# A change to a kernel

A Trainium2 kernel in raw Bass. Each change is traced through the code before it is run; then its result is given, and at the end why.

## The inputs

From the reference program:

~~~python
kernel_name = 'mk_perceiver_d4_seqx_r4_0a58b2'
~~~

The reference program's inputs, by name, type and shape:

~~~text
x: float32 [1, 128, 256]
ctx_768: float32 [1, 12544, 192]
mask_BxS2_bf1: bool [1, 12544]
L0_xattn_Wq: float32 [256, 256]
L0_xattn_Wk: float32 [192, 256]
L0_xattn_Wv: float32 [192, 256]
L0_xattn_Wo: float32 [256, 256]
L0_attn_W_qkv: float32 [768, 256]
L0_attn_b_qkv: float32 [768]
L0_attn_W_out: float32 [256, 256]
L0_attn_b_out: float32 [256]
L0_attn_W_gate: float32 [256, 256]
L0_attn_b_gate: float32 [256]
L0_attn_scale_gain: float32 [11, 16]
L0_attn_W_qscale: float32 [11, 16]
L0_attn_identity_bypass: float32 [16]
L0_ffn_gate_w: float32 [8, 256]
L0_ffn_w_gate: float32 [8, 1024, 256]
L0_ffn_w_up: float32 [8, 1024, 256]
L0_ffn_w_down: float32 [8, 256, 1024]
L1_xattn_Wq: float32 [256, 256]
L1_xattn_bq: float32 [256]
L1_xattn_Wk: float32 [192, 256]
L1_xattn_bk: float32 [256]
L1_xattn_Wv: float32 [192, 256]
L1_xattn_bv: float32 [256]
L1_xattn_Wo: float32 [256, 256]
L1_xattn_bo: float32 [256]
L1_attn_w_qkv: float32 [256, 768]
L1_attn_wo: float32 [256, 256]
L1_attn_lambda_q1: float32 [16]
L1_attn_lambda_q2: float32 [16]
L1_attn_lambda_k1: float32 [16]
L1_attn_lambda_k2: float32 [16]
L1_attn_norm_w: float32 [16, 16]
L1_ffn_router_w: float32 [8, 256]
L1_ffn_w1: float32 [8, 1024, 256]
L1_ffn_b1: float32 [8, 1024]
L1_ffn_w2: float32 [8, 256, 1024]
L1_ffn_b2: float32 [8, 256]
L2_xattn_Wq: float32 [256, 256]
L2_xattn_bq: float32 [256]
L2_xattn_Wk: float32 [192, 256]
L2_xattn_bk: float32 [256]
L2_xattn_Wv: float32 [192, 256]
L2_xattn_bv: float32 [256]
L2_xattn_Wo: float32 [256, 256]
L2_xattn_bo: float32 [256]
L2_attn_wq: float32 [256, 256]
L2_attn_wk: float32 [256, 256]
L2_attn_wv: float32 [256, 256]
L2_attn_wo: float32 [256, 256]
L2_ffn_Ws: float32 [256, 8]
L2_ffn_bs: float32 [8]
L2_ffn_W1: float32 [8, 256, 1024]
L2_ffn_b1: float32 [8, 1024]
L2_ffn_W2: float32 [8, 1024, 256]
L2_ffn_b2: float32 [8, 256]
L3_xattn_Wq: float32 [256, 1024]
L3_xattn_Wk: float32 [192, 1024]
L3_xattn_Wv: float32 [192, 1024]
L3_xattn_Wo: float32 [1024, 256]
L3_xattn_bo: float32 [256]
L3_xattn_q_down: float32 [256, 32]
L3_xattn_q_up: float32 [32, 1024]
L3_xattn_q_alpha: float32 [1]
L3_xattn_k_down: float32 [192, 32]
L3_xattn_k_up: float32 [32, 1024]
L3_xattn_k_alpha: float32 [1]
L3_xattn_v_down: float32 [192, 32]
L3_xattn_v_up: float32 [32, 1024]
L3_xattn_v_alpha: float32 [1]
L3_xattn_o_down: float32 [1024, 32]
L3_xattn_o_up: float32 [32, 256]
L3_xattn_o_alpha: float32 [1]
L3_xattn_Wk_ipa: float32 [192, 1024]
L3_xattn_Wv_ipa: float32 [192, 1024]
L3_attn_w_q: float32 [16, 64, 256]
L3_attn_w_k: float32 [16, 64, 256]
L3_attn_w_v: float32 [16, 64, 256]
L3_attn_w_o: float32 [1024, 256]
L3_ffn_Wg: float32 [256, 8]
L3_ffn_W1: float32 [8, 256, 1024]
L3_ffn_b1: float32 [8, 1024]
L3_ffn_W2: float32 [8, 1024, 256]
L3_ffn_b2: float32 [8, 256]
L3_ffn_Ws1: float32 [256, 1024]
L3_ffn_bs1: float32 [1024]
L3_ffn_Ws2: float32 [1024, 256]
L3_ffn_bs2: float32 [256]
~~~

## The kernel

This version passes the check below. Parts that the changes do not touch are left out, as marked.

~~~python
from contextlib import ExitStack
import numpy as np
import concourse.bass as bass
from concourse import mybir
F32 = mybir.dt.float32
BF16 = mybir.dt.bfloat16
F32R = mybir.dt.float32r
U8 = mybir.dt.uint8
U32 = mybir.dt.uint32
I32 = mybir.dt.int32
ALU = mybir.AluOpType
ACT = mybir.ActivationFunctionType
AX = mybir.AxisListType
T = 128
D = 256
DG = D // 128
H = 16
HD = D // H
C = 192
C1 = C - 128
NK = 12544
CH = 1792
NCH = NK // CH
TPC = CH // 128
# ... lines 25 to 27 left out
VW = HD + 1
SEG = 6 * HD
# ... lines 30 to 32 left out
class Stage:
    def __init__(self, nc, ctx, tag):
        self.nc, self.ctx, self.tag, self.sems = nc, ctx, tag, {}
    def sem(self, name):
        if name not in self.sems:
            self.sems[name] = self.nc.alloc_semaphore(f"{self.tag}_{name}")
        return self.sems[name]
    def sb(self, name, shape, dt=F32):
        return self.ctx.enter_context(self.nc.sbuf_tensor(f"{self.tag}_{name}", shape, dt))
# ... lines 42 to 51 left out
def at_least(eng, sem, value):
    if isinstance(value, int) and value <= 0:
        return
    eng.wait_ge(sem, value)
# ... lines 56 to 62 left out
def dram(ap, offset, pattern):
    return bass.AP(ap.tensor, offset, pattern)
def bank(g, n, lo=0, hi=BANK):
    return g.ps[:, n * BANK + lo:n * BANK + hi]
# ... lines 67 to 83 left out
        last = pe.transpose(bank(g, 7, k * 128, k * 128 + 128), g.xn[:, k * 128:k * 128 + 128], g.ident)
# ... lines 85 to 87 left out
        st = Stage(nc, ctx, "setup")
# ... lines 89 to 117 left out
def project_context(nc, g, a):
    NL = 3
    W = CH // 2
# ... lines 121 to 124 left out
    with ExitStack() as ctx:
        st = Stage(nc, ctx, "proj")
        sem, written = st.sem, g.drain.sem
        mask8, maskf = st.sb("mask8", [128, NK // 128], U8), st.sb("maskf", [128, NK // 128])
        some = st.sb("some", [128, 1])
        drop, drop_bf = st.sb("drop", [128, NK // 128]), st.sb("drop_bf", [128, NK // 128], BF16)
# ... lines 131 to 147 left out
        qparts = spare[:, DG * D + 2 * D:DG * D + 2 * D + 3 * D // 2].bitcast(BF16).rearrange("p (i n) -> p i n", i=3)
# ... lines 149 to 163 left out
        def _(sp):
            def load(i):
# ... lines 166 to 168 left out
                sp.dma_start(raw_a[i % 2][:], a["ctxT"][0:128, keys]).then_inc(sem(f"ctx{i % 2}"), 16)
                for copy in range(2):
                    sp.dma_start(raw_b[i % 2][copy * C1:copy * C1 + C1, :], a["ctxT"][128:C, keys])\
                      .then_inc(sem(f"ctx{i % 2}"), 16)
            def load_weights(l, w, name, landed):
                cols = slice(l * D, l * D + D)
                sp.dma_start(w_a[:, w, cols], a[f"L{l}_xattn_{name}"][0:128, :]).then_inc(landed, 16)
                for copy in range(2):
                    sp.dma_start(w_b[copy * C1:copy * C1 + C1, w, cols], a[f"L{l}_xattn_{name}"][128:C, :])\
                      .then_inc(landed, 16)
            def store_parts(u):
# ... lines 180 to 182 left out
                dst = dram(g.key_parts, ((l * 3) * D + k * 128) * NK + i * W, [[NK, 128], [D * NK, 3], [1, W]])
                sp.dma_start(dst, parts[u % RING][:]).then_inc(written(f"parts_out{u % RING}"), 16)
# ... lines 185 to 188 left out
            for l in range(1, NL):
                for k in range(DG):
                    sp.dma_start(bk[:, l, k:k + 1], dram(a[f"L{l}_xattn_bk"], 128 * k, [[1, 128], [1, 1]]))\
# ... lines 192 to 196 left out
            sp.dma_start(dram(g.mask_row, 0, [[NK // 128, 128], [1, NK // 128]]), drop_bf[:])\
# ... lines 198 to 206 left out
        def _(pe):
            def key_tile(i, n):
# ... lines 209 to 211 left out
                for j, (w, x) in enumerate(((wh_a, high_a), (wh_a, low_a), (wl_a, high_a), (wh_b, both_b), (wl_b, both_b))):
# ... lines 213 to 216 left out
            def value_tile(i, t):
# ... lines 218 to 220 left out
                for j, (x, w) in enumerate(((high_a, wh_a), (high_a, wl_a), (low_a, wh_a), (both_b, wh_b), (both_b, wl_b))):
# ... lines 222 to 234 left out
            for k in range(DG):
                for j in range(DG):
                    last = pe.matmul(bank(g, 4, k * T, k * T + T), wq[:, j, k * 128:k * 128 + 128],
                                     g.xnT[:, j, :], start=(j == 0), stop=(j == DG - 1), skip_group_check=True)
# ... lines 239 to 256 left out
        def _(act):
# ... lines 258 to 263 left out
            def middle(u):
                act.wait_ge(sem("rest"), u + 1)
                act.copy(parts[u % RING][:, 1, :], rest[u % 2][:]).then_inc(sem("middle"), 1)
# ... lines 267 to 274 left out
            def round_key_weights(l):
                cols = slice(l * D, l * D + D)
                act.wait_ge(sem(f"key_weights{l}"), KEY_LOADS[l])
                act.copy(wh_a[:, 0, cols], w_a[:, 0, cols]).then_inc(sem("key_weights_rounded"), 1)
                act.copy(wh_b[:, 0, cols], w_b[:, 0, cols]).then_inc(sem("key_weights_rounded"), 1)
            def round_value_weights():
                act.wait_ge(sem("value_weights"), 16 * 3 * NL)
                act.copy(wh_a[:, 1, :], w_a[:, 1, :]).then_inc(sem("value_weights_rounded"), 1)
                act.copy(wh_b[:, 1, :], w_b[:, 1, :]).then_inc(sem("value_weights_rounded"), 1)
            def store_values(c, l):
                act.wait_ge(sem("values"), TPC * (c + 1))
                dst = dram(g.values, l * g.layer_values + c * 128 * H * TPC * VW,
                           [[H * TPC * VW, 128], [1, H * TPC * VW]])
                src = values[c % 2][:, l * H:l * H + H, :, :].rearrange("p h t e -> p (h t e)")
                act.dma_start(dst, src).then_inc(written(f"values_out{l}_{c % 2}"), 16)
            act.dma_start(mask8[:], a["mask"].rearrange("(p n) -> p n", p=128)).then_inc(sem("mask"), 16)
            act.dma_start(w_a[:, 0, 0:D], a["L0_xattn_Wk"][0:128, :]).then_inc(sem("key_weights0"), 16)
            for copy in range(2):
                act.dma_start(w_b[copy * C1:copy * C1 + C1, 0, 0:D], a["L0_xattn_Wk"][128:C, :])\
# ... lines 294 to 305 left out
            act.wait_ge(sem("qparts"), 1)
            act.dma_start(dram(g.query_parts, 0, [[T, 128], [D * T, 3], [128 * T, DG], [1, T]]),
                          qparts.rearrange("p i (k t) -> p i k t", k=DG)).then_inc(written("query_out"), 16)
# ... lines 309 to 321 left out
        def _(dve):
# ... lines 323 to 349 left out
            def split_query():
                link(dve.tensor_copy(qparts[:, 0, :], q))
                link(dve.tensor_tensor(qrest, q, qparts[:, 0, :], ALU.subtract))
                link(dve.tensor_copy(qparts[:, 1, :], qrest))
                dve.tensor_tensor(qparts[:, 2, :], qrest, qparts[:, 1, :], ALU.subtract).then_inc(sem("qparts"), 1)
# ... lines 355 to 406 left out
        def _(pool):
            norm_gpsimd(pool, g, st)
            for l in range(1, NL):
                cols = slice(l * D, l * D + D)
                for i, (w, high, low) in enumerate(((w_a, wh_a, wl_a), (w_b, wh_b, wl_b))):
# ... lines 412 to 420 left out
    return pool.tensor_tensor(out, in_, g.zeros[:, 0:in_.shape[1]], ALU.add)
def streamed_cross_attention(layer):
    masked, biased = layer == 0, layer > 0
    prepares = layer == 2
    FLOOR = -1e20 if masked else -3.4e38
    FIRST = 1 if masked else 0
# ... lines 427 to 433 stand in the diff
    RING = DEEP * NCH
    LEAD = 9
    NU = H * NCH
    GROUP = 4
    NG = NU * TPC // GROUP
    HELD = 4 * TPC
# ... lines 440 to 446 left out
    def stage(nc, g, a):
        with ExitStack() as ctx:
            st = Stage(nc, ctx, name)
            sem = st.sem
            if masked:
                st.adopt(g.drain)
            if not masked:
# ... lines 454 to 459 stand in the diff
            tops = st.sb("tops", [T, 2, 2 * NCH + 1])
            maxrest = st.sb("maxrest", [T, 1])
            maxparts = [st.sb(f"maxparts{i}", [T, 32], BF16) for i in range(2)]
            max_rows = [st.sb(f"max_rows{i}", [T, 32], BF16) for i in range(2)]
            q_stack = st.sb("q_stack", [128, H, T], BF16)
            keys = st.sb("keys", [128, RING, CH], BF16)
# ... lines 466 to 480 left out
            if prepares:
                n3 = "L3_xattn_"
                k_up, v_up = probs[0:RANK, 0:ID], probs[0:RANK, ID:2 * ID]
                k_downT, v_downT = probs[0:RANK, 2 * ID:2 * ID + C], probs[0:RANK, 2 * ID + C:2 * ID + 2 * C]
                at = 2 * ID + 2 * C
                wk_ipa_a, wv_ipa_a = probs[:, at:at + ID], probs[:, at + ID:at + 2 * ID]
                at += 2 * ID
                wk_ipa_b, wv_ipa_b = probs[0:C1, at:at + ID], probs[0:C1, at + ID:at + 2 * ID]
                at += 2 * ID
                ipa_a, ipa_b = probs[:, at:at + IPA], probs[0:C1, at + IPA:at + 2 * IPA]
                at += 2 * IPA
                rep_a, rep_b = probs[:, at:at + H * IPA], probs[0:C1, at + H * IPA:at + 2 * H * IPA]
            def stack_rows(eng, row):
                src = dram(g.query_parts, QUERY_ROWS[row] * D * T, [[T, HD], [HD * T, H], [1, T]])
                eng.dma_start(q_stack[row:SEG:6, :, :], src).then_inc(sem("stack"), 16)
            def ones_rows(eng, slot, n, landed):
                eng.dma_start(keys[P1:P2, slot:slot + n, :], dram(g.ones_row, 0, [[0, 3], [0, n], [1, CH]]))\
                   .then_inc(landed, 16)
            def mask_rows(eng, slot, landed):
                eng.dma_start(keys[SEG:P1, slot:slot + NCH, :],
                              dram(g.mask_row, 0, [[NK, 1], [CH, NCH], [1, CH]])).then_inc(landed, 16)
# ... lines 502 to 507 left out
            def fill_values(eng, h, c, n):
                slot = h % DEEP * NCH + c
                src = dram(g.values, layer * g.layer_values + (c * 128 * H + h) * TPC * VW,
                           [[H * TPC * VW, 128], [128 * H * TPC * VW, n], [1, TPC * VW]])
                eng.dma_start(values[:, slot:slot + n, :, :].rearrange("p n t e -> p n (t e)"), src)\
                   .then_inc(sem(f"values{h % DEEP}_{c}"), 16)
            @block.sync
            def _(sp):
                def fill_keys(h, c, n):
                    slot, landed = h % DEEP * NCH + c, sem(f"fill{h % DEEP}_{c}" if h > 1 else f"first{h}_{c}")
                    for row, part in enumerate(KEY_ROWS):
                        src = dram(g.key_parts, ((layer * 3 + part) * D + h * HD) * NK + c * CH,
                                   [[NK, HD], [1, n * CH]])
                        dst = keys[row:SEG:6, slot:slot + n, :].rearrange("p n k -> p (n k)")
                        sp.dma_start(dst, src).then_inc(landed, 16)
                if masked:
# ... lines 524 to 533 left out
                    ones_rows(sp, 2 * NCH, NCH, sem("late_rows"))
                    mask_rows(sp, 2 * NCH, sem("late_rows"))
                else:
                    for c, n in PAIRS:
                        fill_keys(0, c, n)
                    for c, n in PAIRS:
# ... lines 540 to 545 stand in the diff
                            if h >= DEEP:
                                sp.wait_ge(sem("scores"), -(-((h - DEEP) * NCH + c + n) * TPC // GROUP))
                            fill_keys(h, c, n)
                        if h > DEEP:
                            sp.wait_ge(sem("sums"), (h - 1 - DEEP) * NCH + c + n)
                        fill_values(sp, h - 1, c, n)
            @block.tensor
            def _(pe):
                if not masked:
# ... lines 555 to 563 left out
                if prepares:
                    pe.wait_ge(sem("low_rank"), 16 * 7)
                    for i in range(IG):
                        pe.matmul(bank(g, 4 + i // 2, i % 2 * C, i % 2 * C + C), k_up[:, i * 128:i * 128 + 128], k_downT,
                                  start=True, stop=True, skip_group_check=True).then_inc(sem("wk_in_psum"), 1)
                    for j in range(2):
                        cols = slice(j * BANK, j * BANK + BANK)
                        pe.matmul(bank(g, j), v_downT[:, 0:128], v_up[:, cols], start=True, stop=True)
# ... lines 572 to 586 stand in the diff
                        last = pe.matmul(top_slot(n)[:, s, :], q_stack[0:P1, h, :],
                                         keys[0:P1, v % RING, key:key + WIN // 2], start=True, stop=True)
                    last.then_inc(sem("top"), 1)
                def scores(k):
                    h = (k * GROUP + GROUP - 1) // (NCH * TPC)
                    pe.wait_ge(sem("shifted"), 4 * (h + 1))
                    if k == 0:
                        pe.wait_ge(sem("key_rows"), 16)
                        if prepares:
                            pe.wait_ge(sem("v_ipa"), 2)
                    at_least(pe, sem("probs"), k - 2)
                    for i in range(GROUP):
                        tile = k * GROUP + i
                        u, key = tile // TPC, tile % TPC * 128
                        last = pe.matmul(score_bank(k)[:, i * 128:i * 128 + 128], keys[0:P2, u % RING, key:key + 128],
                                         q_stack[0:P2, u // NCH, :], start=True, stop=True, skip_group_check=True)
                    last.then_inc(sem("scores"), 1)
                def sums(u):
# ... lines 605 to 613 left out
                    for t in range(first, end):
                        row, at = 32 * (t % 4), (h * NCH * TPC + t) % HELD * 128
                        last = pe.matmul(sum_bank[row:row + VW, :], values[:, (h * NCH + t // TPC) % RING, t % TPC, :],
                                         probs[:, at:at + 128], start=(t < 4), stop=(t >= NCH * TPC - 4),
                                         skip_group_check=True)
                    last.then_inc(sem("sums"), 1)
                def gather(heads):
                    for h in heads:
                        pe.wait_ge(sem("tiles"), h + 1)
                        pe.matmul(gathered[:, h * VW:h * VW + VW], tiles[:, h, :], g.sel[:, 0:VW],
# ... lines 624 to 630 stand in the diff
                        last = pe.matmul(out, wk_ipa_b[:, cols], ipa_b, start=False, stop=True, skip_group_check=True)
                    last.then_inc(sem("k_ipa_in_psum"), 1)
                def ipa_values(j):
                    pe.wait_ge(sem("rep"), 2)
                    cols, out = slice(j * BANK, j * BANK + BANK), bank(g, 5 + j)[0:H * IPA, :]
                    pe.matmul(out, rep_a, wv_ipa_a[:, cols], start=True, stop=False)
                    pe.matmul(out, rep_b, wv_ipa_b[:, cols], start=False, stop=True).then_inc(sem("v_ipa_in_psum"), 1)
                for u in range(-LEAD, NU + 2):
                    v, k = u + LEAD, (u * TPC + GROUP // 2) // GROUP
                    ahead, now = v < NU, 0 <= u < NU
                    if prepares and u == -5:
                        ipa_keys()
                    if prepares and u in (-4, -3):
# ... lines 644 to 646 left out
                        scores(k + 1)
                    if ahead:
                        top(v, 0)
                    if now:
                        scores(k + 2)
                    if ahead:
# ... lines 653 to 658 stand in the diff
                    if 1 <= u <= NU:
                        sums(u - 1)
# ... lines 661 to 668 stand in the diff
                            act.dma_start(dst, a[n3 + name3]).then_inc(sem("low_rank"), 16)
# ... lines 670 to 681 stand in the diff
                        mask_rows(act, p * NCH, sem("mask_rows"))
                    act.wait_ge(sem("stack_zero"), 1)
                    act.dma_start(q_stack[SEG:P1, :, :],
                                  g.ones_bf[0:1, :].unsqueeze(1).to_broadcast([1, H, T]))\
# ... lines 686 to 700 stand in the diff
                        act.wait_ge(sem("v_ipa_in_psum"), j + 1)
                        act.copy(g.v_ipa[:, j * BANK:j * BANK + BANK], bank(g, 5 + j)[0:H * IPA, :])\
                           .then_inc(sem("v_ipa"), 1)
                if masked:
                    for l in range(1, 3):
                        dst = dram(g.values, l * g.layer_values + (NCH - 1) * 128 * H * TPC * VW,
                                   [[H * TPC * VW, 128], [1, H * TPC * VW]])
                        src = g.held[:, l * H:l * H + H, :, :].rearrange("p h t e -> p (h t e)")
                        act.dma_start(dst, src).then_inc(g.drain.sem(f"values_out{l}_0"), 16)
# ... lines 710 to 714 left out
                def copy_tiles(h):
                    act.wait_ge(sem("sums"), NCH * (h + 1))
                    act.copy(tiles[:, h, :], sum_bank).then_inc(sem("tiles"), 1)
# ... lines 718 to 727 left out
                if masked:
                    for l in range(1, 3):
                        values_drained(act, l, (0,))
            @block.gpsimd
            def _(pool):
                link = chain(pool, sem("pool_step"))
# ... lines 734 to 739 stand in the diff
                for i in range(2):
                    link(pool.memset(maxparts[i][:], 1.0))
                def split(h):
                    pool.wait_ge(sem("negmax"), h + 1)
                    at_least(pool, sem("turned"), h - 1)
                    m, n, parts = neg_all[:, h:h + 1], 3 * h, maxparts[h % 2][:, FIRST:FIRST + 3]
# ... lines 746 to 754 left out
                def place(h):
                    pool.wait_ge(sem("turned"), h + 1)
                    for i in range(4):
                        pool.tensor_copy(q_stack[96:100, h, 32 * i:32 * i + 32], max_rows[h % 2][32 * i:32 * i + 4, :])\
                            .then_inc(sem("shifted"), 1)
                        pool.wait_ge(sem("shifted"), 4 * h + i + 1)
                def mask_values():
                    v = g.v_ipa.rearrange("p (h d) -> p h d", h=H)
                    pool.wait_ge(sem("v_ipa"), 2)
                    link(pool.affine_select(out=v, in_=v, compare_op=ALU.is_ge, fill=0.0, base=0,
                                            pattern=[[-IPA, H], [0, DH3]], channel_multiplier=1))
                    link(pool.affine_select(out=v, in_=v, compare_op=ALU.is_ge, fill=0.0, base=IPA - 1,
                                            pattern=[[IPA, H], [0, DH3]], channel_multiplier=-1))
                if prepares:
                    pool.wait_ge(sem("ipa_loads"), 16 * 6)
                    for out, in_, parts in ((rep_a, ipa_a, 128), (rep_b, ipa_b, C1)):
                        pool.tensor_copy(out.rearrange("p (h j) -> p h j", j=IPA),
                                         in_.unsqueeze(1).to_broadcast([parts, H, IPA])).then_inc(sem("rep"), 1)
                for h in range(H):
                    split(h)
                    place(h)
                    if prepares and h == 0:
                        mask_values()
            @block.vector
            def _(dve):
                link = chain(dve, sem("dve_step"))
                if not masked:
# ... lines 782 to 787 left out
                    link(dve.tensor_copy(qparts[:, 0], q[:]))
                    link(dve.tensor_tensor(qrest[:, 0], q[:], qparts[:, 0], ALU.subtract))
                    link(dve.tensor_copy(qparts[:, 1], qrest[:, 0]))
                    dve.tensor_tensor(qparts[:, 2], qrest[:, 0], qparts[:, 1], ALU.subtract).then_inc(sem("qparts"), 1)
                if prepares:
# ... lines 793 to 795 left out
                    for i in range(0, IG, 2):
                        dve.wait_ge(sem("wk_in_psum"), i + 2)
                        wk = g.wkT[:, i:i + 2, :].rearrange("p i c -> p (i c)")
                        dve.scalar_tensor_tensor(out=wk, in0=bank(g, 4 + i // 2, 0, 2 * C), scalar=g.alpha3[:, 1:2], in1=wk,
                                                 op0=ALU.mult, op1=ALU.add).then_inc(sem("wk"), 1)
# ... lines 801 to 834 left out
def stacked_cross_attention(layer, clamped=False):
    masked, biased = layer == 0, layer > 0
    FLOOR = -CLAMP if clamped else -1e20 if masked else -3.4e38
    P1 = SEG + 4 if masked else SEG
    P2 = SEG + 4 if masked else SEG + 3
    name = f"L{layer}_xattn"
    LOADS = 5 if masked else 4
    STACK = 16 * (7 if masked else 6)
    AHEAD = 2
    def stage(nc, g, a):
        with ExitStack() as ctx:
# ... lines 846 to 850 left out
            qparts = st.sb("qparts", [128, 3, DG, T], BF16)
# ... lines 852 to 870 left out
            if masked:
                mask8, maskf = st.sb("mask8", [128, NK // 128], U8), st.sb("maskf", [128, NK // 128])
                some, any_key = st.sb("some", [128, 1]), st.sb("any_key", [128, 1])
                drop, drop_bf = st.sb("drop", [128, NK // 128]), st.sb("drop_bf", [128, NK // 128], BF16)
# ... lines 875 to 882 left out
            def _(sp):
                def fill(c, h):
                    for part, at, copies in ((0, 0, 3), (1, 3, 2), (2, 5, 1)):
                        src = dram(g.key_parts, ((layer * 3 + part) * D + h * HD) * NK + c * CH,
                                   [[NK, HD], [0, copies], [1, CH]])
                        sp.dma_start(keys[at * HD:(at + copies) * HD, h, :], src).then_inc(sem(f"head{h}"), 16)
                    if masked:
                        sp.dma_start(keys[SEG + 3:SEG + 4, h, :], dram(g.mask_row, c * CH, [[CH, 1], [1, CH]]))\
                          .then_inc(sem(f"head{h}"), 16)
                    src = dram(g.values, layer * g.layer_values + (c * (128 * H) + h) * (TPC * VW),
                               [[H * TPC * VW, 128], [1, TPC * VW]])
                    sp.dma_start(values[:, h, :, :].rearrange("p t e -> p (t e)"), src)\
                      .then_inc(sem(f"head{h}"), 16)
                sp.dma_start(wq[:], a[f"{name}_Wq"].rearrange("(k p) n -> p k n", p=128)).then_inc(sem("wq"), 16)
                if biased:
                    for k in range(DG):
                        sp.dma_start(bq[:, k:k + 1], dram(a[f"{name}_bq"], 128 * k, [[1, 128], [1, 1]]))\
                          .then_inc(sem("wq"), 16)
                if masked:
                    sp.dma_start(mask8[:], a["mask"].rearrange("(p n) -> p n", p=128)).then_inc(sem("mask"), 16)
                    sp.wait_ge(sem("drop"), 1)
                    sp.dma_start(dram(g.mask_row, 0, [[NK // 128, 128], [1, NK // 128]]), drop_bf[:])\
                      .then_inc(sem("mask"), 16)
                    sp.wait_ge(sem("mask"), 32)
                sp.dma_start(keys[SEG:SEG + 3, :, :].rearrange("p h (n t) -> p (h n) t", t=128),
# ... lines 908 to 911 left out
                sp.wait_ge(sem("qparts"), 1)
                for part in range(3):
                    sp.dma_start(dram(g.query_parts, part * D * T, [[T, 128], [128 * T, DG], [1, T]]),
                                 qparts[:, part, :, :]).then_inc(sem("qparts_out"), 16)
                sp.wait_ge(sem("qparts_out"), 48)
                for at, copies in ((0, 3), (3, 2), (5, 1)):
                    for part in range(copies):
                        src = dram(g.query_parts, part * D * T, [[T, HD], [HD * T, H], [1, T]])
                        sp.dma_start(q_top[at * HD + part:(at + copies) * HD:copies, :, :], src)\
                          .then_inc(sem("stack"), 16)
                if masked:
                    sp.wait_ge(sem("top_zero"), 1)
                    sp.dma_start(q_top[SEG + 3:SEG + 4, :, :],
                                 g.ones_bf[0:1, :].unsqueeze(1).to_broadcast([1, H, T]))\
                      .then_inc(sem("stack"), 16)
# ... lines 927 to 935 left out
            def _(pe):
# ... lines 937 to 944 left out
                if masked:
# ... lines 946 to 948 left out
                pe.wait_ge(sem("stack"), STACK)
# ... lines 950 to 957 left out
                def turn_max(u, h):
# ... lines 959 to 962 left out
                    pe.transpose(small_bf, maxparts[h % 2][:], g.ident_bf[:]).then_inc(sem("max_turned"), 1)
# ... lines 964 to 967 left out
                def scores(u, h, gr):
# ... lines 969 to 971 left out
                    for t in range(GT):
                        key = (gr * GT + t) * 128
                        last = pe.matmul(score_banks(gr)[:, t * 128:t * 128 + 128],
                                         keys[0:P2, h, key:key + 128], q_shift[0:P2, h, :],
                                         start=True, stop=True, skip_group_check=True)
                    last.then_inc(sem("scores"), 1)
                def sums(u, h, gr):
# ... lines 979 to 981 left out
                    for t in range(GT):
                        tile = gr * GT + t
                        row = 32 * (tile % 4)
                        last = pe.matmul(bank(g, 6, 0, T)[row:row + VW, :], values[:, h, tile, :],
                                         probs[gr][:, t * 128:t * 128 + 128],
                                         start=(tile < 4), stop=(tile >= TPC - 4), skip_group_check=True)
# ... lines 988 to 1029 left out
            def _(act):
# ... lines 1031 to 1034 left out
                def copy_tiles(u):
                    act.wait_ge(sem("sums"), 2 * (u + 1))
                    at_least(act, sem("gathered"), u)
                    act.copy(tiles[:], bank(g, 6, 0, T)).then_inc(sem("tiles"), 1)
# ... lines 1039 to 1041 left out
                def chunk(c, first=False, last=False):
                    for h in range(H):
                        u = c * H + h
                        if clamped and not (last and h == H - 1):
                            act.wait_ge(sem("max_turned"), u + 2)
                            at_least(act, sem("low_in_psum"), u + 1)
                            act.copy(max_rows[:], small_bf).then_inc(sem("max_rows"), 1)
# ... lines 1049 to 1055 left out
                if clamped:
                    act.wait_ge(sem("max_turned"), 1)
                    act.copy(max_rows[:], small_bf).then_inc(sem("max_rows"), 1)
# ... lines 1059 to 1124 left out
            def _(dve):
# ... lines 1126 to 1146 left out
                dve.tensor_copy(qparts[:, 0], q[:]).then_inc(sem("q"), 1)
# ... lines 1148 to 1150 left out
                dve.tensor_tensor(qparts[:, 2], qrest[:, 0], qparts[:, 1], ALU.subtract).then_inc(sem("qparts"), 1)
# ... lines 1152 to 1210 left out
                dve.wait_ge(sem("stack"), STACK)
# ... lines 1212 to 1224 left out
def query_weights(eng, g, a, layer):
    landed = g.ahead[layer].sem("wq")
    eng.dma_start(g.wq[:], a[f"L{layer}_xattn_Wq"].rearrange("(k p) n -> p k n", p=128)).then_inc(landed, 16)
    for k in range(DG):
        eng.dma_start(g.bq[:, k:k + 1], dram(a[f"L{layer}_xattn_bq"], 128 * k, [[1, 128], [1, 1]])).then_inc(landed, 16)
def layer3_weights(eng, g, a):
# ... lines 1231 to 1233 left out
    eng.dma_start(g.wv_b[:], a[n + "Wv"][128:C, :]).then_inc(landed, 16)
# ... lines 1235 to 1238 left out
def finish_cross_attention(layer):
    biased, clipped = layer > 0, layer == 1
    name = f"L{layer}_xattn"
    def stage(nc, g, a):
        with ExitStack() as ctx:
# ... lines 1244 to 1254 left out
            def _(sp):
# ... lines 1256 to 1259 left out
                if clipped:
                    sp.dma_start(wv_a[:], a[f"{name}_Wv"][0:128, :]).then_inc(sem("loads"), 16)
                    sp.dma_start(wv_b[:], a[f"{name}_Wv"][128:C, :]).then_inc(sem("loads"), 16)
# ... lines 1263 to 1314 left out
def clip_guard(nc, g):
    SMALLEST = 104.0
    with ExitStack() as ctx:
        st = Stage(nc, ctx, "clip_guard")
        sem = st.sem
        fits, low_enough = st.sb("fits", [T, H]), st.sb("low_enough", [T, H])
        row = st.sb("row", [T, 1])
        block = st.block()
        @block.vector
        def _(dve):
# ... lines 1325 to 1328 left out
            dve.tensor_reduce(row[:], fits[:], AX.X, ALU.min).then_inc(sem("row"), 1)
# ... lines 1330 to 1332 left out
        def _(pe):
            pe.wait_ge(sem("row"), 1)
            pe.matmul(bank(g, 0, 0, 1), g.ones[:], row[:], start=True, stop=True).then_inc(sem("fitting"), 1)
# ... lines 1336 to 1342 left out
ID = H * DH3
IG = ID // 128
RANK = 32
IPA = 4
CW = C + 1
TW = 2 * C + 2
def wide_buffers(nc, g, ctx):
    def sb(name, shape, dt=F32):
        return ctx.enter_context(nc.sbuf_tensor(f"wide_{name}", shape, dt))
# ... lines 1352 to 1358 left out
def load_chunk(sp, g, a, c, sem):
    keys = slice(c * CH, c * CH + CH)
    sp.dma_start(g.ctx_a[:], a["ctxT"][0:128, keys]).then_inc(sem, 16)
    for copy in range(2):
        sp.dma_start(g.ctx_b[copy * C1:copy * C1 + C1, :], a["ctxT"][128:C, keys]).then_inc(sem, 16)
    src = dram(a["ctx"], c * CH * C, [[C, 128], [128 * C, TPC], [1, C]])
    sp.dma_start(g.tok[:], src).then_inc(sem, 16)
# ... lines 1366 to 1381 left out
def absorbed_queries(nc, g, a):
    n = "L3_xattn_"
    with ExitStack() as ctx:
        st = Stage(nc, ctx, "L3_q")
        sem = st.sem
# ... lines 1387 to 1396 left out
        def _(pe):
# ... lines 1398 to 1419 left out
            for h in range(H):
# ... lines 1421 to 1424 left out
                pe.matmul(out[:, 0:T], wkT[rows, i, 0:128], qT[rows, i, :], start=True, stop=True,
                          skip_group_check=True)
# ... lines 1427 to 1442 left out
        def _(pool):
            norm_gpsimd(pool, g, st)
            pool.memset(g.tokens[:, :, :, C:C + 1].bitcast(F32), 1.0).then_inc(sem("token_ones"), 1)
            pool.memset(g.tokens[:, :, :, C + 1:C + 2].bitcast(F32), 0.0).then_inc(sem("token_ones"), 1)
# ... lines 1447 to 1451 left out
        def _(dve):
# ... lines 1453 to 1462 left out
            for odd in range(2):
                s = bank(g, 3 + odd, 0, IG * IPA).rearrange("p (i j) -> p i j", j=IPA)
                mine = slice(odd, H, 2)
# ... lines 1466 to 1482 left out
            dve.tensor_copy(pT[:], bank(g, 0, 0, T)[0:H * IPA, :]).then_inc(sem("pT"), 1)
# ... lines 1484 to 1486 left out
def absorbed_cross_attention(nc, g, a):
    with ExitStack() as ctx:
        st = Stage(nc, ctx, "L3_units")
        sem = st.sem
# ... lines 1491 to 1551 left out
        def _(act):
# ... lines 1553 to 1562 left out
            def keep_high(u, gr):
                act.wait_ge(sem("turned"), 2 * u + gr + 1)
                at_least(act, sem("sums"), 2 * (u - 1) + gr + 1)
                act.copy(high[gr][:], turned_banks(gr)).then_inc(sem("high"), 1)
# ... lines 1567 to 1586 left out
        def _(dve):
# ... lines 1588 to 1611 left out
            def take(u):
                h, part = u % H, bank(g, 6 + u % 2, 0, TW)
                dve.wait_ge(sem("sums"), 2 * (u + 1))
                dve.wait_ge(sem("factor"), u + 1)
                dve.scalar_tensor_tensor(out=acc[:, h, :], in0=acc[:, h, :], scalar=factor[:, u % 4:u % 4 + 1],
                                         in1=part[:, 0:CW], op0=ALU.mult, op1=ALU.add).then_inc(sem("scaled"), 1)
# ... lines 1618 to 1641 left out
def finish_absorbed(nc, g, a):
    n = "L3_xattn_"
    with ExitStack() as ctx:
        st = Stage(nc, ctx, "L3_out")
        sem = st.sem
# ... lines 1647 to 1656 left out
        def _(sp):
            for dst, src in ((wo[:], a[n + "Wo"].rearrange("(i p) d -> p i d", p=128)),
# ... lines 1659 to 1661 left out
                sp.dma_start(dst, src).then_inc(sem("loads"), 16)
        @block.tensor
        def _(pe):
            pe.wait_ge(sem("o"), 1)
            for h in range(H + 1):
                if h < H:
# ... lines 1668 to 1671 left out
                    pe.transpose(b[0:C1, T:2 * T], o[:, h, 128:C], g.ident).then_inc(sem("oT_in_psum"), 1)
                if h > 0:
# ... lines 1674 to 1678 left out
                    last = pe.matmul(b, oT_b[j % 2][:], g.wv_b[:, cols], start=False, stop=True,
                                     skip_group_check=True)
# ... lines 1681 to 1697 left out
        def _(act):
            for h in range(H):
# ... lines 1700 to 1704 left out
                act.copy(oT_b[h % 2][:], b[0:C1, T:2 * T]).then_inc(sem("oT"), 1)
# ... lines 1706 to 1735 left out
    def __init__(self, st, n, width, lhsT, rhs, value, mask=None):
        self.st, self.n, self.nb, self.width = st, n, n // 4, width
# ... lines 1738 to 1745 left out
        sem, nb = self.st.sem, self.nb
# ... lines 1747 to 1770 left out
        sem = self.st.sem
# ... lines 1772 to 1793 left out
        sem, nb = self.st.sem, self.nb
# ... lines 1795 to 1813 left out
    sem = st.sem
    pe.wait_ge(sem("attn"), 1)
    for k in range(DG):
        last = pe.transpose(bank(g, base, k * 128, k * 128 + 128), src[:, k * 128:k * 128 + 128], g.ident)
# ... lines 1818 to 1820 left out
        last = pe.matmul(bank(g, base + 1, 0, D), srcT[:, k, :], w[:, k, :], start=(k == 0), stop=(k == DG - 1))
    last.then_inc(sem("y"), 1)
def add_projected(dve, g, st, srcT, base):
    sem = st.sem
# ... lines 1825 to 1832 left out
        st = Stage(nc, ctx, "L1_attn")
        sem = st.sem
# ... lines 1835 to 1935 left out
        st = Stage(nc, ctx, "L2_attn")
        sem = st.sem
# ... lines 1938 to 2021 left out
def causal_attention(nc, g, a):
    n = "L3_attn_"
    with ExitStack() as ctx:
        st = Stage(nc, ctx, "L3_attn")
        sem = st.sem
        wq, wk, wv = (st.sb(f"w{i}", [128, DG, ID]) for i in "qkv")
# ... lines 2028 to 2073 left out
        def _(act):
# ... lines 2075 to 2079 left out
            for j in range(2):
                act.copy(v[:, j * BANK:j * BANK + BANK], bank(g, 4 + j)).then_inc(sem("v"), 1)
# ... lines 2082 to 2116 left out
def wavelet_mixing(nc, g, a):
# ... lines 2118 to 2125 left out
    with ExitStack() as ctx:
        st = Stage(nc, ctx, "L0_attn")
        sem = st.sem
# ... lines 2129 to 2135 left out
        weight, part = st.sb("weight", [T, NO, H]), st.sb("part", [T, N2, H])
# ... lines 2137 to 2274 left out
FF = 1024
FG = FF // 128
# ... lines 2277 to 2279 left out
def expert_ffn(layer, router, w1, w2, w_up=None, router_bias=None, b1=None, b2=None, shared=None, picks=None,
# ... lines 2281 to 2284 left out
    LEAD = 1 if w_up else 2
    def stage(nc, g, a):
        with ExitStack() as ctx:
# ... lines 2288 to 2321 left out
            def _(sp):
                def load(e, par, name1, name2, nameup=None, at=None):
                    at = e if at is None else at
                    at_least(sp, sem("inner_in_psum"), 2 * e - 2)
                    for buf, name in ((w1_buf, name1), (up_buf, nameup)):
                        if name:
                            src = dram(a[n + name], at * (D * FF), [[FF, 128], [128 * FF, DG], [1, FF]])
                            sp.dma_start(buf[par][:], src).then_inc(sem(f"w1_{par}"), 16)
                    at_least(sp, sem("back"), 2 * e - 2)
                    src = dram(a[n + name2], at * (D * FF), [[D, 128], [128 * D, FG], [1, D]])
                    sp.dma_start(w2_buf[par][:], src).then_inc(sem(f"w2_{par}"), 16)
# ... lines 2333 to 2451 left out
            def _(dve):
# ... lines 2453 to 2482 left out
                else:
# ... lines 2484 to 2486 left out
                    mine = probs[:].unsqueeze(2).to_broadcast(wide)
# ... lines 2488 to 2550 left out
def gathered_experts(layer, attention, ahead, router, w1, w2, picks, w_up=None, router_bias=None, b1=None, b2=None,
# ... lines 2552 to 2554 left out
    G = 128 // SL
# ... lines 2556 to 2561 left out
    def stage(nc, g, a):
        with ExitStack() as outer:
# ... lines 2564 to 2572 left out
            def load_weights(sp, name, e):
                if name == w2:
                    src = dram(a[n + name], e * (D * FF), [[D, 128], [128 * D, FG], [1, D]])
                    sp.dma_start(w2_of(e).rearrange("p (j d) -> p j d", j=FG), src).then_inc(wst.sem(f"w2_{e}"), 16)
                else:
                    buf = w1_buf if name == w1 else up_buf
                    src = dram(a[n + name], e * (D * FF), [[FF, 128], [128 * FF, DG], [1, FF]])
                    sp.dma_start(buf[:, e, :].rearrange("p (k f) -> p k f", k=DG), src).then_inc(wst.sem(f"w1_{e}"), 16)
# ... lines 2581 to 2594 left out
    def experts(nc, g, wst, router_w, bias, b1_rows, b2_rows, w1_buf, up_buf, w2_of, load_weights):
        with ExitStack() as ctx:
# ... lines 2597 to 2625 left out
            def _(pe):
# ... lines 2627 to 2650 left out
                def inner_products(group, half):
                    mine = range(group * G, group * G + G)
# ... lines 2653 to 2657 left out
                    if b1:
                        pe.wait_ge(sem("owner"), 1)
                        pe.matmul(gate_bank(group, half), owner[:, group * G:group * G + G, :].rearrange("o e s -> o (e s)"),
                                  b1_rows[:, half * HALF:half * HALF + HALF], start=True, stop=False,
                                  skip_group_check=True)
# ... lines 2663 to 2680 left out
                def back(group):
                    mine = range(group * G, group * G + G)
# ... lines 2683 to 2685 left out
                    for j in range(FG):
                        for e in mine:
                            rows = slice(e % G * SL, e % G * SL + SL)
                            last = pe.matmul(bank(g, 4 + group, 0, D)[rows, :], actT[:, group, j, rows],
                                             w2_of(e)[:, j * D:j * D + D], start=(j == 0), stop=(j == FG - 1),
                                             skip_group_check=True)
# ... lines 2692 to 2717 left out
            def _(act):
                act.wait_ge(sem("logits_shifted"), 1)
                act.activation(probs[:], probs[:], ACT.Exp).then_inc(sem("logits_exp"), 1)
                def part(buf, group, half):
# ... lines 2722 to 2763 left out
            def _(dve):
# ... lines 2765 to 2808 left out
                def part(buf, group, half):
# ... lines 2810 to 2850 left out
def build(nc, a, out, stages=None):
    with ExitStack() as ctx:
        g = Shared()
        def sb(name, shape, dt=F32):
            return ctx.enter_context(nc.sbuf_tensor(name, shape, dt))
        g.ps = ctx.enter_context(nc.psum_tensor("psum", [128, 8 * BANK], F32))
# ... lines 2857 to 2861 left out
        g.ident_bf = sb("ident_bf", [128, 128], BF16)
# ... lines 2863 to 2869 left out
        g.key_parts = nc.dram_tensor("key_parts", (3, 3, D, NK), BF16, kind="Internal").ap()
        g.layer_values = H * NCH * 128 * TPC * VW
        g.values = nc.dram_tensor("values_scratch", (3, NCH, 128, H, TPC * VW), F32, kind="Internal").ap()
        g.query_parts = nc.dram_tensor("query_parts", (3, D, T), BF16, kind="Internal").ap()
# ... lines 2874 to 2895 left out
        st = Stage(nc, ctx, "store")
# ... lines 2897 to 2901 left out
def first_cross_attention(nc, g, a):
    with ExitStack() as ctx:
        g.held = ctx.enter_context(nc.sbuf_tensor("held", [128, 3 * H, TPC, VW], F32))
# ... lines 2905 to 2947 left out
~~~

## The check

Each version is built for the chip and then run in the instruction-level simulator with its race detector on. The run must end, and the outputs must be finite and agree with the reference within bounds. A version can fail by a data race, a semaphore race, a deadlock, NaN or inf, wrong values, a read of memory that it has not written, or a refusal by the build. The simulator fills memory that was never written with NaN and refuses most reads of bytes that still belong to an earlier tile.

## Change 1, to the kernel above

~~~diff
--- before.py
+++ after.py
@@ -427,7 +427,8 @@
     P1 = SEG + FIRST
     P2 = P1 + 3
     name = f"L{layer}_xattn"
-    STACK = 16 * (7 if masked else 6)
+    STACK = 16 * 7
+    FOUR = 4
     KEY_ROWS, QUERY_ROWS = (0, 0, 0, 1, 1, 2), (0, 1, 2, 0, 1, 0)
     WIN = CH // 2
     DEEP = 3
@@ -454,6 +455,7 @@
                 st.adopt(g.ahead[layer])
                 if prepares:
                     st.adopt(g.layer3)
+                pick = st.sb("pick", [128, 3, 128 // HD, HD, 6], BF16)
                 q = st.sb("q", [128, DG, T])
                 qrest = st.sb("qrest", [128, 2, DG, T])
                 qparts = st.sb("qparts", [128, 3, DG, T], BF16)
@@ -540,6 +542,11 @@
                         fill_keys(1, c, n)
                         if c == 0:
                             ones_rows(sp, 0, RING, sem("key_rows"))
+                if prepares:
+                    for dst, src in ((ipa_a, a["ctxT"][0:128, NK - IPA:NK]), (ipa_b, a["ctxT"][128:C, NK - IPA:NK]),
+                                     (wk_ipa_a, a[n3 + "Wk_ipa"][0:128, :]), (wk_ipa_b, a[n3 + "Wk_ipa"][128:C, :]),
+                                     (wv_ipa_a, a[n3 + "Wv_ipa"][0:128, :]), (wv_ipa_b, a[n3 + "Wv_ipa"][128:C, :])):
+                        sp.dma_start(dst, src).then_inc(sem("ipa_loads"), 16)
                 for h in range(2, H + 1):
                     for c, n in HALVES:
                         if h < H:
@@ -572,15 +579,33 @@
                         pe.matmul(bank(g, 2 + j)[0:C1, :], v_downT[:, 128:C], v_up[:, cols], start=True, stop=True)\
                           .then_inc(sem("wv_in_psum"), 1)
                     pe.wait_ge(sem("wv"), 4)
-                pe.wait_ge(sem("stack"), STACK)
+                def stack_four(four):
+                    at_least(pe, sem("stack"), four - 2)
+                    for i in range(FOUR):
+                        h = four * FOUR + i
+                        for part in range(3):
+                            last = pe.matmul(bank(g, 4 + four % 3, i * T, i * T + T)[0:SEG, :],
+                                             pick[:, part, h % 8, :, :].rearrange("p d r -> p (d r)"),
+                                             qparts[:, part, h // 8, :], start=(part == 0), stop=(part == 2),
+                                             skip_group_check=True)
+                    last.then_inc(sem("stack_in_psum"), 1)
                 if masked:
+                    pe.wait_ge(sem("stack"), STACK)
                     pe.wait_ge(sem("mask_rows"), 32)
+                else:
+                    pe.wait_ge(sem("qparts"), 1)
+                    pe.wait_ge(sem("pick"), 6)
+                    if prepares:
+                        pe.wait_ge(sem("wk"), 4)
+                    stack_four(0)
                 def top(v, w):
                     h, c, n = v // NCH, v % NCH, 2 * v + w
                     if masked and w == 0 and v == 2 * NCH:
                         pe.wait_ge(sem("late_rows"), 32)
                     if w == 0 and c in dict(groups(h)):
                         pe.wait_ge(sem(f"fill{h % DEEP}_{c}" if h > 1 else f"first{h}_{c}"), 96 * fills(h))
+                    if not masked and w == 0 and v % (FOUR * NCH) == 0:
+                        pe.wait_ge(sem("stack"), h // FOUR + 1)
                     at_least(pe, sem("maxed"), n - 1)
                     for s in range(2):
                         key = w * WIN + s * (WIN // 2)
@@ -624,7 +649,7 @@
                                   start=True, stop=True, skip_group_check=True).then_inc(sem("gathered"), 1)
                 def ipa_keys():
                     pe.wait_ge(sem("ipa_loads"), 16 * 6)
-                    pe.wait_ge(sem("wk"), 4)
+                    pe.wait_ge(sem("stack"), FOUR)
                     for i in range(IG):
                         cols, out = slice(i * 128, i * 128 + 128), bank(g, 4, i * IPA, i * IPA + IPA)
                         pe.matmul(out, wk_ipa_a[:, cols], ipa_a, start=True, stop=False, skip_group_check=True)
@@ -653,6 +678,8 @@
                         top(v, 1)
                     if now and u % 2 == 0:
                         scores(k + 3)
+                    if not masked and 1 <= u + LEAD < FOUR:
+                        stack_four(u + LEAD)
                     if u == NU - 2:
                         pe.wait_ge(sem("maxed"), 2 * NU)
                         gather(range(H - 2))
@@ -661,8 +688,14 @@
                 gather(range(H - 2, H))
             @block.scalar
             def _(act):
+                def keep_stack(four):
+                    act.wait_ge(sem("stack_in_psum"), four + 1)
+                    act.copy(q_stack[0:SEG, four * FOUR:four * FOUR + FOUR, :].rearrange("p h t -> p (h t)"),
+                             bank(g, 4 + four % 3)[0:SEG, :]).then_inc(sem("stack"), 1)
                 if masked:
                     act.wait_ge(g.drain.sem("query_out"), 16)
+                    for row in range(6):
+                        stack_rows(act, row)
                 else:
                     if prepares:
                         for dst, name3 in ((k_downT, "k_down_T"), (k_up, "k_up"), (v_downT, "v_down_T"), (v_up, "v_up")):
@@ -670,12 +703,7 @@
                         for i, which in enumerate("qkv"):
                             act.dma_start(g.alpha3[:, i:i + 1], row_view(a[f"{n3}{which}_alpha"], 0, 1))\
                                .then_inc(sem("low_rank"), 16)
-                    act.wait_ge(sem("qparts"), 1)
-                    act.dma_start(dram(g.query_parts, 0, [[T, 128], [D * T, 3], [128 * T, DG], [1, T]]), qparts[:])\
-                       .then_inc(sem("qparts_out"), 16)
-                    act.wait_ge(sem("qparts_out"), 16)
-                for row in range(6):
-                    stack_rows(act, row)
+                    keep_stack(0)
                 if masked:
                     act.wait_ge(g.drain.sem("mask_out"), 16)
                     for p in range(2):
@@ -686,15 +714,11 @@
                        .then_inc(sem("stack"), 16)
                     parts_drained(act)
                     values_drained(act, 0, range(2))
-                else:
-                    act.wait_ge(sem("stack"), STACK)
                 for c, n in HALVES:
                     fill_values(act, 0, c, n)
+                for four in range(1, 1 if masked else FOUR):
+                    keep_stack(four)
                 if prepares:
-                    for dst, src in ((ipa_a, a["ctxT"][0:128, NK - IPA:NK]), (ipa_b, a["ctxT"][128:C, NK - IPA:NK]),
-                                     (wk_ipa_a, a[n3 + "Wk_ipa"][0:128, :]), (wk_ipa_b, a[n3 + "Wk_ipa"][128:C, :]),
-                                     (wv_ipa_a, a[n3 + "Wv_ipa"][0:128, :]), (wv_ipa_b, a[n3 + "Wv_ipa"][128:C, :])):
-                        act.dma_start(dst, src).then_inc(sem("ipa_loads"), 16)
                     act.wait_ge(sem("k_ipa_in_psum"), 1)
                     act.copy(g.k_ipa[:].rearrange("p i j -> p (i j)"), bank(g, 4, 0, IG * IPA)).then_inc(sem("k_ipa"), 1)
                     for j in range(2):
@@ -734,6 +758,11 @@
                 if not masked:
                     norm_gpsimd(pool, g, st)
                     pool.wait_ge(sem("rstd"), 1)
+                    pool.memset(pick[:], 0.0).then_inc(sem("pick_zero"), 1)
+                    pool.wait_ge(sem("pick_zero"), 1)
+                    mine = g.ident_bf[:].rearrange("p (h d) -> p h d", d=HD)
+                    for row, part in enumerate(QUERY_ROWS):
+                        pool.tensor_copy(pick[:, part, :, :, row], mine).then_inc(sem("pick"), 1)
                 if masked:
                     pool.memset(q_stack[96:128, :, :], 0.0).then_inc(sem("stack_zero"), 1)
                     pool.wait_ge(sem("stack_zero"), 1)
~~~

### Trace

1. The hunks in order.
 - Constants: `STACK` becomes 112 everywhere; `FOUR = 4`.
 - New SBUF `pick`, [128,3,8,16,6] bf16, for unmasked layers.
 - The six `ipa_loads` DMAs move from scalar to sync.
 - PE gains `stack_four`, on banks 4, 5, 6, 4, with `stack_in_psum`; `top` gains a `stack` wait.
 - `ipa_keys` waits `stack` 4 in place of `wk` 4.
 - The unit loop calls `stack_four(u + LEAD)`.
 - Scalar gains `keep_stack`; the DRAM round trip through `query_parts` goes for unmasked layers.
 - GpSimd builds `pick`.

2. Does `pick` select the right rows? `mine` is the bf16 identity as [128, 8, 16]. `pick[:, part, h, d, row]` is 1 where p = 16h+d, for rows whose `QUERY_ROWS` entry is that part. Head 9 uses `pick[:, part, 1]` and `qparts[:, part, 1, :]`, that is channels 128+16+d, which is 9*16+d. Output partition is d*6+row, the same as the old `q_stack[row:SEG:6]`. For each row only one part has a nonzero selector, so the fp32 sum is an exact bf16 value and the cast loses nothing. Rows 0 to 95 of all heads are covered by four copies of four heads. The values agree.

3. Who writes `pick` before its first read? The pool memset is followed by a wait on `pick_zero`, then six copies each incrementing `pick`. PE waits `pick` 6 and `qparts` 1. Each copy stays on its own partitions in SBUF, so operands are legal for GpSimd. The tile adds 3*8*16*6*2 = 4608 bytes per partition; the total cannot be formed from the printed lines.

4. Accumulation in a bank: four heads use columns 0, 128, 256 and 384 of one 2 KiB bank. Each head's `start=True` clears the bank's bits, but the previous head has already finished its three parts. As the Trainium skill's PSUM page states, only bits are cleared, not data, so finished columns stay. Output is 96 partitions by 512 fp32, one bank. Closed.

5. Masked layer: `for row in range(6)` gives 96 and the ones row gives 16, so 112 meets `STACK`. `range(1, 1)` is empty, and `stack_four` is never called. Closed.

6. Could the start deadlock in layer 2? Scalar issues seven `low_rank` DMAs, then waits `stack_in_psum` 1. PE waits `low_rank` 112, emits the wk and wv products, waits `wv` 4, `qparts`, `pick` 6, `wk` 4, then issues `stack_four(0)`. DVE produces `qparts` before its `wk` loop; no scalar instruction is needed for `qparts`. The increments of `wv` are in lines left out, with none in the printed start of scalar. `keep_stack(1..3)` need u = -8, -7, -6, whose tops need first fills from sync and `maxed`. No cycle shows.

7. Top waits: v=0 waits `stack` 1, v=28 waits 2, v=56 waits 3, v=84 waits 4. Heads 0, 4, 8, 12 begin there, so q_stack rows 0 to 95 are written before each read. Pool's `place` writes rows 96 to 99, disjoint from scalar's 0 to 95. Closed by partition range.

8. The moved loads target `probs[:, at:...]` from column 2432 to 6536, below HELD*128 = 7168 and disjoint from the low-rank columns. The waits for `ipa_loads` 96 are matched by six DMAs on sync. In layer 2 `scores(0)` waits `v_ipa` 2, after PE has read those operands, so exp cannot overwrite them. Closed.

9. Reuse of banks by `stack_four` itself: `stack_four(3)` writes bank 4 again and waits `stack` >= 1, so `keep_stack(0)` has read it. Banks 5 and 6 were last read in layer 2 by DVE's wk loop, closed by `wk` 4 ahead of `stack_four(0)`.

10. Who writes banks 4 to 6 next? In layer 2, `ipa_keys` at u=-5 writes bank 4 after `stack` 4, so all four scalar copies are complete; `ipa_values` on banks 5 and 6 follow in PE order. Later scores are ordered too. Layer 2 closes.

11. In layer 1 `prepares` is false, so neither `ipa_keys` nor the `v_ipa` wait exists. The next writer is `scores`. `score_bank` is in lines left out. Its geometry can be inferred: `at_least(pe, sem("probs"), k - 2)` makes a ring of three, GROUP*128 = 512 columns fills a bank each, and `top` uses 448-column windows in pairs in two slots, four banks. Banks 4, 5, 6 are the natural ring, consistent with layer 2 holding `scores(0)` until `v_ipa` has emptied banks 5 and 6.

12. Run layer 1 by hand. At u=-8, -7, -6 PE fills banks 5, 6, 4. Around u=0 it reaches `scores(0)`, `scores(1)`, `scores(2)`. Their waits are `shifted` 4, `key_rows` 16, and `probs` at least -2, -1, 0, which emit nothing. The latest `stack` value PE has waited for is 1, from v=0 and from `stack_four(3)`; the wait for 2 comes only at v=28, u=19. Is there an indirect path from scalar? `shifted` comes from pool, which waits `negmax` and `turned`; `maxed` follows PE's tops. The printed parts show no scalar link: `place` reads four rows in each 32-row block, the form of a VectorE 32x32 transpose. Scalar's copies only feed `stack`.

13. So `keep_stack(1)`, `(2)`, `(3)` read banks 5, 6, 4 while nothing makes PE hold `scores(1)`, `(2)`, `(0)` on those banks. `scores(3)` waits `probs` 1, produced after the copies, and is ordered. The first three are not. Eighteen tops usually leave time enough, but elapsed time is no order. The Trainium skill's PSUM page asks for semaphore guards by bank and quadrant, since TensorE and ScalarE on one bank collide.

14. Weighing: selection, counts, masked layer, layer 2 and deadlock paths close. The remaining fault is the missing order in layer 1 between scalar's reads of the staging banks and the first three score groups. It rests on the inferred `score_bank` and on hidden DVE and pool lines holding no scalar dependence. The forecast is a data race on PSUM; if it is otherwise ordered, the version should pass.

Verdict before the run: it fails with a data race (chance of passing: 42 in 100).

### Result

The version failed with a data race.

~~~text
PsumBankConflict: PSUM bank conflict (core 0): PE WRITE(psum) and the earlier Activation READ(psum) both use PSUM bank 4, partitions 0-31, and nothing orders them: the earlier instruction is Activation instruction #668 and engine PE is only synchronized with Activation instructions through #663.
Prior Instruction I-17110 : ACT TensorCopy wait:S[L1_xattn_stack_in_psum]>=4 out=[dt.bfloat16@L1_xattn_q_stack_set+1536:[[2048, 96], [1, 512]]] in=[dt.float32@psum_set+2048:[[4096, 96], [1, 512]]]  update:S[L1_xattn_stack]++1
Current Instruction I-12258 :  PE Matmult wait:S[L1_xattn_key_rows]>=16 out=[dt.float32@psum_set+2048:[[4096, 128], [1, 128]]] in=[dt.bfloat16@L1_xattn_q_stack_set:[[2048, 99], [1, 128]], dt.bfloat16@L1_xattn_keys_set:[[37632, 99], [1, 128]]] start_tensor_calc=True stop_tensor_calc=True tile_size=(128, 128) tile_position=(0, 0) 
~~~

## Trying a fix

Steps 12 and 13 found it. `+2048` is bank 4, and the Activation read waiting `stack_in_psum` 4 is `keep_stack(3)`. PE, writing in `scores(0)`, is synchronized only through #663, before #668. PE needs `stack` 4 before the first score group, which also guards banks 5 and 6.

~~~diff
--- before.py
+++ after.py
@@ -620,4 +620,6 @@
                         if prepares:
                             pe.wait_ge(sem("v_ipa"), 2)
+                        if not masked:
+                            pe.wait_ge(sem("stack"), FOUR)
                     at_least(pe, sem("probs"), k - 2)
                     for i in range(GROUP):
~~~

All four scalar copies increment `stack` once each, so a count of 4 means that every staging bank has been read before `scores(0)`; PE order carries this to later groups. The copies need only `stack_four(1..3)`, issued by u=-6, ahead of the scores, so no cycle appears. Layer 2 already waits for this count in `ipa_keys`, and the masked layer skips the wait. The remaining risk is a second fault hidden behind this one, in layer 2 or in left-out lines. Chance of passing: 88 in 100.

The patched version passed the check.

The run confirms that layer 1 passes with the wait; the patched version was not run on a chip. It cures the fault. Bank 4 is read by the last of the four copies, so `scores(0)` waits for no more than it needs; in layer 2 the wait is redundant. "The copies need only `stack_four(1..3)`" is false: `keep_stack(0)` needs `stack_four(0)`, issued before the loop. That scores reuse banks 5 and 6 rests on the left-out `score_bank`; a count of 4 shows that all three staging banks have been read, whichever bank a score group takes.

## Why change 1 failed

The rule comes from the message and the Trainium skill's PSUM page: two engines on one bank and quadrant need a semaphore between them. Before the change `q_stack` was filled by DMA, so scalar read no staging bank. By that page an overlap on a chip raises an error and spoils the read. A late copy would also take score data as queries. Whether it happens depends on timing, not run.

The trace in hindsight. Steps 12 and 13 decided it: no wait above `stack` 1 precedes the first score groups in layer 1.

Step 13 is false in "Eighteen tops usually leave time enough". `stack_four(3)` is issued at u = -6, after the tops of v = 3, so only v = 4 to 8, ten tops, lie between it and u = 0. For `stack_four(1)`, at u = -8, v = 2 to 8 give fourteen. Eighteen is the total for v = 0 to 8.

Step 11 inferred `score_bank` from left-out lines; the message confirms bank 4 for group 0. Step 12's lack of a link through pool or DVE was also a guess, and the message settles it for this pair. Collisions on banks 5 and 6 were not reported; they are likely in the failing version, and the patched version's wait for all four copies covers them too.

To carry over. When a change stages data through PSUM banks that a later loop reuses, check that the loop's first write to each bank is ordered after the last staging read of that bank, in every layer variant. A ring wait such as `probs` at k - 2 orders nothing for the first groups, and a wait that only one variant executes does not protect the other.
